# A change to a kernel

A Trainium2 kernel in raw Bass. Each change is traced through the code before it is run; then its result is given, and at the end why.

## The reference

~~~python
import numpy as np
import jax
import jax.numpy as jnp
def _softmax(x, axis=-1):
    return jax.nn.softmax(x, axis=axis)
def _gelu(x):
    return jax.nn.gelu(x, approximate=True)
def _silu(x):
    return jax.nn.silu(x)
def _sigmoid(x):
    return jax.nn.sigmoid(x)
def _layernorm(x, axis=-1, eps=1e-05):
    m = jnp.mean(x, axis=axis, keepdims=True)
    v = jnp.var(x, axis=axis, keepdims=True)
    return (x - m) / jnp.sqrt(v + eps)
def _scatter_add(tgt, idx, src, axis=0):
    return tgt.at[idx].add(src)
def _segment_sum(src, seg, n):
    return jax.ops.segment_sum(src, seg, n)
kernel_name = 'mk_seq_postln_d1_jaxref_r4_b8af93'
def setup_inputs(seed: int=0):
    np.random.seed(seed)
    _w = jnp.asarray
    def _L0_attn_setup():
        import jax, jax.numpy as jnp
        import numpy as np
        OFFSETS = sorted(set(range(0, 33)) | {48, 64, 96, 128, 192, 64, 96, 128, 192, 256, 384})
        B, N, D, H = (2, 512, 256, 16)
        HD = D // H
        def _shift(t, delta, n):
            if delta == 0:
                return t
            if delta >= n:
                return jnp.zeros_like(t)
            return jnp.pad(t[:, :, :n - delta], ((0, 0), (0, 0), (delta, 0), (0, 0)))
        key = jax.random.key(seed)
        ks = jax.random.split(key, 4)
        x = jax.random.normal(ks[0], (B, N, D), jnp.float32)
        Wqkv = jax.random.normal(ks[1], (D, 3 * D), jnp.float32) * D ** (-0.5)
        bqkv = jnp.zeros((3 * D,), jnp.float32)
        Wout = jax.random.normal(ks[2], (D, D), jnp.float32) * D ** (-0.5)
        bout = jnp.zeros((D,), jnp.float32)
        Wgate = jax.random.normal(ks[3], (D, D), jnp.float32) * D ** (-0.5)
        bgate = jnp.full((D,), 2.0, jnp.float32)
        alphas = np.linspace(0.2, 2.0, H, dtype=np.float32)
        deltas = np.log1p(np.asarray(OFFSETS, dtype=np.float32))
        pos_bias = jnp.asarray(-deltas[:, None] * alphas[None, :], jnp.float32)
        return dict(x=x, Wqkv=Wqkv, bqkv=bqkv, Wout=Wout, bout=bout, Wgate=Wgate, bgate=bgate, pos_bias=pos_bias)
    _L0_attn_in = _L0_attn_setup()
    def _L0_ffn_setup():
        import jax, jax.numpy as jnp
        import numpy as np
        B, T, C, E, K, CAP, H = (8, 512, 256, 8, 2, 1024, 1024)
        key = jax.random.key(seed)
        ks = jax.random.split(key, 6)
        s = 0.02
        return {'x': jax.random.normal(ks[0], (B, T, C), jnp.float32), 'rw1': s * jax.random.normal(ks[1], (C, H), jnp.float32), 'rb1': jnp.zeros((H,), jnp.float32), 'rw2': s * jax.random.normal(ks[2], (H, E), jnp.float32), 'rb2': jnp.zeros((E,), jnp.float32), 'ew1': s * jax.random.normal(ks[3], (E, C, H), jnp.float32), 'eb1': jnp.zeros((E, H), jnp.float32), 'ew2': s * jax.random.normal(ks[4], (E, H, C), jnp.float32), 'eb2': jnp.zeros((E, C), jnp.float32)}
    _L0_ffn_in = _L0_ffn_setup()
    _d = {'L0_attn_x': _L0_attn_in['x'], 'L0_attn_Wqkv': _L0_attn_in['Wqkv'], 'L0_attn_bqkv': _L0_attn_in['bqkv'], 'L0_attn_Wout': _L0_attn_in['Wout'], 'L0_attn_bout': _L0_attn_in['bout'], 'L0_attn_Wgate': _L0_attn_in['Wgate'], 'L0_attn_bgate': _L0_attn_in['bgate'], 'L0_attn_pos_bias': _L0_attn_in['pos_bias'], 'L0_ffn_rw1': _L0_ffn_in['rw1'], 'L0_ffn_rb1': _L0_ffn_in['rb1'], 'L0_ffn_rw2': _L0_ffn_in['rw2'], 'L0_ffn_rb2': _L0_ffn_in['rb2'], 'L0_ffn_ew1': _L0_ffn_in['ew1'], 'L0_ffn_eb1': _L0_ffn_in['eb1'], 'L0_ffn_ew2': _L0_ffn_in['ew2'], 'L0_ffn_eb2': _L0_ffn_in['eb2']}
    _x0 = _d['L0_attn_x']
    _d['L0_attn_x'] = jax.random.normal(jax.random.fold_in(jax.random.key(seed), 1), (16, 512, 256), dtype=_x0.dtype)
    del _x0
    return _d
def reference(L0_attn_x, L0_attn_Wqkv, L0_attn_bqkv, L0_attn_Wout, L0_attn_bout, L0_attn_Wgate, L0_attn_bgate, L0_attn_pos_bias, L0_ffn_rw1, L0_ffn_rb1, L0_ffn_rw2, L0_ffn_rb2, L0_ffn_ew1, L0_ffn_eb1, L0_ffn_ew2, L0_ffn_eb2):
    def _L0_attn_ref(x, Wqkv, bqkv, Wout, bout, Wgate, bgate, pos_bias):
        import jax, jax.numpy as jnp
        import numpy as np
        OFFSETS = sorted(set(range(0, 33)) | {48, 64, 96, 128, 192, 64, 96, 128, 192, 256, 384})
        B, N, D, H = (2, 512, 256, 16)
        HD = D // H
        def _shift(t, delta, n):
            if delta == 0:
                return t
            if delta >= n:
                return jnp.zeros_like(t)
            return jnp.pad(t[:, :, :n - delta], ((0, 0), (0, 0), (delta, 0), (0, 0)))
        b, n, d = x.shape
        scale = HD ** (-0.5)
        qkv = x @ Wqkv + bqkv
        q, k, v = jnp.split(qkv, 3, axis=-1)
        q = q.reshape(b, n, H, HD).transpose(0, 2, 1, 3)
        k = k.reshape(b, n, H, HD).transpose(0, 2, 1, 3)
        v = v.reshape(b, n, H, HD).transpose(0, 2, 1, 3)
        scores = jnp.stack([jnp.einsum('bhnd,bhnd->bhn', q, _shift(k, delta, n)) for delta in OFFSETS], axis=-1) * scale
        scores = scores + pos_bias.T[None, :, None, :]
        invalid = jnp.arange(n)[:, None] < jnp.asarray(OFFSETS)[None, :]
        scores = jnp.where(invalid[None, None], -jnp.inf, scores)
        alpha = jax.nn.softmax(scores, axis=-1)
        out = jnp.zeros_like(q)
        for i, delta in enumerate(OFFSETS):
            out = out + alpha[..., i:i + 1] * _shift(v, delta, n)
        flat = out.transpose(0, 2, 1, 3).reshape(b, n, d)
        gate = jax.nn.sigmoid(x @ Wgate + bgate)
        return flat * gate @ Wout + bout
    def _L0_ffn_ref(x, rw1, rb1, rw2, rb2, ew1, eb1, ew2, eb2):
        import jax, jax.numpy as jnp
        import numpy as np
        B, T, C, E, K, CAP, H = (8, 512, 256, 8, 2, 1024, 1024)
        Bx, Tx, Cx = x.shape
        N = Bx * Tx
        logits = jax.nn.relu(x @ rw1 + rb1) @ rw2 + rb2
        vals, ids = jax.lax.top_k(logits, K)
        probs = jax.nn.softmax(vals, axis=-1)
        ids_f = ids.reshape(N * K)
        probs_f = probs.reshape(N * K)
        xr = jnp.repeat(x.reshape(N, Cx), K, axis=0)
        m = jax.nn.one_hot(ids_f, E, dtype=jnp.int32)
        pos = jnp.cumsum(m, axis=0) - 1
        pos_tok = jnp.take_along_axis(pos, ids_f[:, None], axis=1)[:, 0]
        keep = (pos_tok < CAP).astype(x.dtype)
        pos_c = jnp.clip(pos_tok, 0, CAP - 1)
        disp = jnp.zeros((E, CAP, Cx), x.dtype).at[ids_f, pos_c].add(xr * keep[:, None])
        h = jax.nn.relu(jnp.einsum('enc,ech->enh', disp, ew1) + eb1[:, None, :])
        eo = jnp.einsum('enh,ehc->enc', h, ew2) + eb2[:, None, :]
        y = eo[ids_f, pos_c] * (probs_f * keep)[:, None]
        return y.reshape(Bx, Tx, K, Cx).sum(axis=2)
    x = L0_attn_x
    x = _layernorm(x + _L0_attn_ref(x, L0_attn_Wqkv, L0_attn_bqkv, L0_attn_Wout, L0_attn_bout, L0_attn_Wgate, L0_attn_bgate, L0_attn_pos_bias), axis=-1)
    x = _layernorm(x + _L0_ffn_ref(x, L0_ffn_rw1, L0_ffn_rb1, L0_ffn_rw2, L0_ffn_rb2, L0_ffn_ew1, L0_ffn_eb1, L0_ffn_ew2, L0_ffn_eb2), axis=-1)
    return x
_drawn_inputs = setup_inputs
def setup_inputs(seed=0):
    import zlib
    import numpy as np
    out = dict(_drawn_inputs(seed))
    spreads = {'L0_attn_bqkv': (0.0, 0.1),
     'L0_attn_bout': (0.0, 0.1),
     'L0_attn_bgate': (2.0, 0.6),
     'L0_ffn_rb1': (0.0, 0.1),
     'L0_ffn_rb2': (0.0, 0.1),
     'L0_ffn_eb1': (0.0, 0.422),
     'L0_ffn_eb2': (0.0, 0.1)}
    factors = {}
    for name, (base, spread) in spreads.items():
        noise = np.random.default_rng([zlib.crc32(name.encode()), seed]).standard_normal(out[name].shape)
        drawn = base * np.exp(spread * noise) if base else spread * noise
        out[name] = jnp.asarray(drawn.astype(out[name].dtype))
    for name, factor in factors.items():
        out[name] = (out[name] * factor).astype(out[name].dtype)
    return out
~~~

## The kernel

This version passes the check below. Parts that the changes do not touch are left out, as marked.

~~~python
import concourse.bass as bass
from concourse import mybir
from contextlib import ExitStack
FP32 = mybir.dt.float32
F16 = mybir.dt.float16
U32 = mybir.dt.uint32
I32 = mybir.dt.int32
ALU = mybir.AluOpType
ACT = mybir.ActivationFunctionType
AX = mybir.AxisListType
P = 128
B, N, D, H = 16, 512, 256, 16
HD = D // H
TILES = N // P
# ... lines 15 to 18 left out
FAR_STEP = 16
E, CAP, FF = 8, 1024, 1024
# ... lines 21 to 26 stand in the diff
NEG16 = -30000.0
DROPPED = 65536.0
PAIRS = H // 2
STACK = 64
MROW = 3 * HD
KST = MROW + 1
# ... lines 33 to 36 left out
CLEARINGS = 8
# ... lines 38 to 57 left out
POOL_HEADS = (0, 2, 3, 5, 9, 11, 13, 14)
# ... lines 59 to 61 left out
class Apart:
    def __init__(self, eng, passed):
        self.eng, self.passed = eng, passed
    def wait_ge(self, sem, value):
        self.eng.wait_ge(sem, value)
        if not isinstance(value, int):
            self.eng.sem_inc(self.passed, 1)
class Batch:
    def __init__(self, i, c, width=2):
        self.i, self.c, self.width = i, c, width
    def at(self, k, plus=0):
        v = k * self.c + plus
        return v if self.i is None else self.i * (self.width * k) + v
    def half(self, k, plus=0):
        v = k * (self.c // self.width) + plus
        return v if self.i is None else self.i * k + v
    @property
    def par(self):
        return self.c % self.width
    def shift(self, d):
        return Batch(self.i, self.c + d, self.width)
    def in_range(self):
        return self.i is not None or 0 <= self.c < B
def wait(eng, sem, value):
    if not isinstance(value, int) or value > 0:
        eng.wait_ge(sem, value)
# ... lines 88 to 108 left out
    bank, before = GP[FIRST_LOOP, stage, part, k]
    it = n.shift(-AHEAD[stage])
    return bank, it.at(GP_PER, before - FIRST_LOOP * GP_PER)
def run_iterations(eng, name, head, part, tail=None):
# ... lines 113 to 129 left out
    with eng.Fori(FIRST_LOOP // 2, (LAST_LOOP + 1) // 2) as i:
        one(Batch(i, 0))
        one(Batch(i, 1))
    for c in range(LAST_LOOP + 1, B + 2):
        one(Batch(None, c))
# ... lines 135 to 140 stand in the diff
    out_rows = out.rearrange("b n d -> (b n) d")
    def dram(name, shape, dt):
        return nc.dram_tensor(name, shape, dt, kind="Internal").ap()
    bias_vec = dram("bias_vec", (H, P, P + N), FP32)
    near_vec = dram("near_vec", (H, 32, 96), F16)
# ... lines 146 to 161 stand in the diff
def attention(nc, g):
    ctx = ExitStack()
    with ctx:
        def sb(name, shape, dt):
            return ctx.enter_context(nc.sbuf_tensor(name, shape, dt))
        def pb(name, shape, dt):
# ... lines 168 to 174 stand in the diff
        pos_bias = g["pos_bias"]
        score_bias = sb("score_bias", [P, 2, PAIRS, N], FP32)
# ... lines 177 to 186 left out
        wr2 = sb("wr2", [P, HT, 2 * E], F16)
        bqk = sb("bqk", [P, 4], FP32)
        bvg = sb("bvg", [P, 2 * D], FP32)
# ... lines 190 to 198 stand in the diff
        rows32 = sb("rows32", [P, 4, N], FP32)
        qk16 = sb("qk16", [P, 2, 4, N], F16)
        qs = [sb(f"qs{i}", [P, PAIRS, N], F16) for i in range(2)]
        ks = [sb(f"ks{i}", [P, PAIRS, N], F16) for i in range(2)]
# ... lines 203 to 216 left out
        stats = sb("stats", [P, TILES, 6], FP32)
        mv = sb("mv", [P, TILES, 2], FP32)
        veps = sb("veps", [P, TILES], FP32)
# ... lines 220 to 226 stand in the diff
        top = sb("top", [P, TILES, 8], FP32)
        topi = sb("topi", [P, TILES, 8], U32)
        topf = sb("topf", [P, TILES, 2], FP32)
        onehot = sb("onehot", [P, TILES, 2, E], FP32)
        chosen = sb("chosen", [P, TILES, E], F16)
        rpos = sb("rpos", [P, TILES, E], FP32)
        rover = sb("rover", [P, TILES, E], FP32)
# ... lines 234 to 240 stand in the diff
        gp = [pb(f"gp{i}", [P, 512], FP32) for i in range(GP_BANKS)]
        st = [pb(f"st{i}", [P, 512], FP32) for i in range(ST_BANKS)]
        opv = pb("opv", [P, 2, TILES, VW], FP32)
        setup(nc, g, locals())
        sp_passed, dve_passed, pool_passed = sem("sp_passed"), sem("dve_passed"), sem("pool_passed")
# ... lines 246 to 262 left out
        rstd_ready, y_ready = sem("rstd_ready"), sem("y_ready")
        yh_ready, yl_ready, y_stored = sem("yh_ready"), sem("yl_ready"), sem("y_stored")
        hid_lo = sem("hid_lo")
# ... lines 266 to 272 stand in the diff
            return gp[bank]
        def drained(eng, n, stage, part, k):
            bank, before = gp_slot(n, stage, part, k)
            eng.wait_ge(gp_drained[bank], before + 1)
# ... lines 277 to 286 left out
        def split_done(eng, n, h):
            mine = [g for g in range(H) if (g in POOL_HEADS) == (h in POOL_HEADS)]
# ... lines 289 to 296 left out
        block = ctx.enter_context(nc.Block())
        @block.sync
        def _(sync):
            sp = Apart(sync, sp_passed)
            def load_x(n):
                wait(sp, xh_ready, n.at(1))
                wait(sp, xl_ready, n.at(1))
                sync.dma_start(xin[:, :, :], g["x_rows"][bass.ds(n.at(N), N), :].rearrange("(t p) d -> p t d", p=P)).then_inc(x_loaded, 16)
            def head(n, h):
                if not n.in_range():
                    return
# ... lines 308 to 314 stand in the diff
                    if n.i is not None or n.c > 0:
                        drained(sp, n.shift(-1), "outp", "w", 1)
                    sync.dma_start(xres[:, :, :], g["x_rows"][bass.ds(n.at(N), N), :].rearrange("(t p) d -> p t d", p=P)).then_inc(xres_loaded, 16)
            def proj(n, part):
# ... lines 319 to 321 left out
                sp.wait_ge(qk_split, n.at(4, 2 * w + 2))
                if w == 0:
                    wait(sp, stack_in[n.par], n.half(192))
# ... lines 325 to 355 left out
            def load_tables():
                for e in range(2):
                    for half in range(2):
                        r = STACK * e + 32 * half
                        sync.dma_start(near_mask[r:r + 32, :, :], window(near_vec, e, 31, 32, 64)).then_inc(tables_in, 16)
                    for gg in range(2):
                        sync.dma_start(far_mask[STACK * e:STACK * e + 32, gg, :, :], window(far_vec, e, 31, 32, 32)).then_inc(tables_in, 16)
# ... lines 363 to 372 stand in the diff
                bank, before = gp_slot(n, stage, part, k)
                wait(pe, gp_drained[bank], before)
# ... lines 375 to 387 left out
            def scores(n, h):
                p, e = h // 2, h % 2
                rows = slice(STACK * e, STACK * e + KST)
# ... lines 391 to 438 left out
            def maxp(n, part):
# ... lines 440 to 453 left out
                for e in (range(2) if part[:4] == "near" else (int(part[3]) % 2,)):
# ... lines 455 to 457 left out
                    if part[:4] == "near":
                        i = int(part[4])
                        rows = slice(r0, r0 + (2 if i == 0 else 1) * 32)
# ... lines 461 to 542 left out
            def weights(n, h):
                bank, before = st_slot(n, h, 2)
                act.wait_ge(st_drained[bank], before + 1)
                wait(act, pv_done, n.at(H, h - 1))
                nc.scalar.activation(p16[:, h % 2, 0, :], sc[:, h % 2, :], ACT.Exp)
                nc.scalar.activation(sc[:, h % 2, :], sc[:, h % 2, :], ACT.Exp).then_inc(exp_ready, 1)
            def tail(it, k):
                if head_at(it, k):
                    weights(*head_at(it, k))
                if k % 2 == 1 and head_at(it, k - 2):
                    evacuate_values(*head_at(it, k - 2))
# ... lines 554 to 623 left out
        def _(dve):
# ... lines 625 to 717 left out
            def rank(n, part):
                RS = 12
                def step(k, instruction):
                    instruction.then_inc(r_step, 1)
                    (alone if k == 2 else dve).wait_ge(r_step, n.at(RS, k))
# ... lines 723 to 739 left out
                elif part == "c":
# ... lines 741 to 746 left out
                    nc.vector.reciprocal(rprob[:, :, 0], rdiff[:, :]).then_inc(w_step, 1)
                    dve.wait_ge(r_step, n.at(RS, 6))
                    nc.vector.tensor_scalar(rover[:, :, :], rpos[:, :, :], float(CAP), DROPPED, ALU.is_ge, ALU.mult).then_inc(r_step, 1)
                    gp_done(nc.vector.tensor_tensor(taken[:, :], bank[:, E * TILES:E * (TILES + 1)], taken[:, :], ALU.add), n, "rank", "c", 0)
                    dve.wait_ge(w_step, n.at(2, 2))
                    nc.vector.tensor_tensor(rprob[:, :, 1], rexp[:, :], rprob[:, :, 0], ALU.mult).then_inc(rprob_ready, 1)
                    dve.wait_ge(r_step, n.at(RS, 7))
                    step(8, nc.vector.tensor_tensor(rpos[:, :, :], rpos[:, :, :], rover[:, :, :], ALU.add))
                    step(9, nc.vector.tensor_tensor(rpos[:, :, :], rpos[:, :, :], expert_row[:, :, :], ALU.add))
# ... lines 756 to 769 stand in the diff
                last = nc.vector.memset(near_mask[STACK * e + 32:STACK * e + 64, :, 0:32], NEG16)
            last.then_inc(mask_ready, 1)
            run_iterations(dve, "dve", head, dict(proj=proj, maxp=maxp, gate0=gate, gate=gate, outp=outp, rout=rout, rank=rank))
        @block.gpsimd
        def _(gpsimd):
# ... lines 775 to 800 left out
            def rank(n, part):
                if part[0] == "s":
                    if part == "s0":
                        if n.i is None and n.c == 0:
                            pool.wait_ge(cleared, 16 * CLEARINGS)
                        pool.wait_ge(sidx_ready, n.at(1, 1))
                        pool.wait_ge(yh_ready, n.at(1, 1))
                        pool.wait_ge(yl_ready, n.at(1, 1))
                    t = int(part[1])
# ... lines 810 to 816 stand in the diff
                    nc.gpsimd.tensor_tensor(og16[:, 1, :, :].rearrange("q t d -> q (t d)"), og[:, :, :].rearrange("q a d -> q (a d)"),
                                            og16[:, 0, :, :].rearrange("q t d -> q (t d)"), ALU.subtract).then_inc(og_lo, 1)
# ... lines 819 to 823 left out
            pool.wait_ge(scattered, 128 * B)
def setup(nc, g, a):
    with ExitStack() as ctx:
        def sem(name):
            return ctx.enter_context(nc.semaphore(name))
        ident, zero_rows = g["ident"], a["y16"]
        bias_vec, near_vec, far_vec, disp, pos_bias = g["bias_vec"], g["near_vec"], g["far_vec"], g["disp"], g["pos_bias"]
# ... lines 831 to 847 left out
        loaded, stored = sem("setup_loaded"), sem("setup_stored")
        hi, lo = sem("setup_hi"), sem("setup_lo")
        base, vec_base, vec_done, biased = sem("setup_base"), sem("vec_base"), sem("vec_done"), sem("setup_biased")
# ... lines 851 to 858 left out
        with nc.Block() as block:
            @block.sync
            def _(sp):
                for dst, src in loads:
                    sp.dma_start(dst, src, allow_slow_non_contiguous=True).then_inc(loaded, 16)
                sp.wait_ge(vec_done, 1)
                for vec, copies, src in ((bias_vec, P, vec_b), (near_vec, 32, vec_n), (far_vec, 32, vec_f)):
                    sp.dma_start(vec, src.unsqueeze(1).to_broadcast([H, copies, vec.shape[2]])).then_inc(stored, 16)
                sp.wait_ge(stored, 48)
            @block.gpsimd
            def _(pool):
# ... lines 870 to 879 left out
                nc.gpsimd.affine_select(out=ident[:, :], in_=ident[:, :], compare_op=ALU.not_equal, fill=1.0,
                                        base=0, pattern=[[-1, P]], channel_multiplier=1)
                nc.gpsimd.affine_select(out=a["before_mat"][:, :], in_=a["before_mat"][:, :], compare_op=ALU.is_gt, fill=0.0,
                                        base=0, pattern=[[1, P]], channel_multiplier=-1).then_inc(base, 1)
                count += 1
                pool.wait_ge(base, count)
                for e in range(2):
                    r = STACK * e
                    for t, rows, c0, blocks in ((a["sel_rest"], slice(r, r + 32), 0, 4), (a["sel_first"], slice(r, r + 32), 32, 3),
                                                (a["sel_first"], slice(r + 32, r + 64), 0, 1)):
                        v = t[rows, c0:c0 + 32 * blocks].rearrange("r (b q) -> r b q", q=32)
                        nc.gpsimd.affine_select(out=v, in_=v, compare_op=ALU.not_equal, fill=1.0, base=0,
                                                pattern=[[0, blocks], [-1, 32]], channel_multiplier=1).then_inc(base, 1)
# ... lines 893 to 901 stand in the diff
                act.wait_ge(loaded, 16 * len(loads))
                for src, h, _ in splits:
                    nc.scalar.activation(h, src, ACT.Copy, scale=WS).then_inc(hi, 1)
                nc.scalar.mul(a["bqk"][:, 0:2], a["bqk"][:, 0:2], HD ** -0.5)
            @block.vector
            def _(dve):
# ... lines 908 to 928 left out
def experts(nc, g):
    ROWS = 512
    GROUPS = CAP // ROWS
    RT = ROWS // P
    with ExitStack() as ctx:
        def sb(name, shape, dt):
# ... lines 935 to 955 stand in the diff
        tr_full = [sem(f"tr_full{i}") for i in range(2)]
        tr_drained = [sem(f"tr_drained{i}") for i in range(2)]
# ... lines 958 to 964 stand in the diff
                step(Batch(None, c), 1)
            with eng.Fori(1, E // 2 - 1) as i:
                for c in range(2):
                    step(Batch(i, c), 0)
                    step(Batch(i, c), 1)
            for c in range(E - 2, E):
                step(Batch(None, c), 0)
                step(Batch(None, c), 1)
        def nxt(e, gr):
            return (e, 1) if gr == 0 else (e.shift(1), 0)
        def prev(e, gr):
            return (e, 0) if gr == 1 else (e.shift(-1), 1)
        def exists(e):
            return e.i is not None or 0 <= e.c < E
        with nc.Block() as block:
            @block.sync
            def _(sp):
                def load_w1(e):
                    wait(sp, w1_lo, e.at(1))
                    sp.dma_start(w1s[:, :, :], g["ew1"].rearrange("e (c p) n -> p (e c) n", p=P)[:, bass.ds(e.at(CT), CT), :]).then_inc(w1_in, 16)
                def load_w2(e):
                    wait(sp, w2_lo, e.at(1))
# ... lines 987 to 996 stand in the diff
                load_w2(Batch(None, 0))
                load_rows(Batch(None, 0), 1)
                sp.dma_start(b2[:, :, :].rearrange("p e d -> p (e d)"), g["eb2"].rearrange("e d -> (e d)").partition_broadcast(P)).then_inc(b2_in, 16)
                def step(e, gr):
# ... lines 1001 to 1012 stand in the diff
                    pe.wait_ge(rows_in[gr], e.at(16, 16))
                    for i in range(2):
                        wait(pe, tr_drained[i], e.at(2, gr))
# ... lines 1016 to 1049 left out
                def step(e, gr):
                    up_product(e, gr)
                    if exists(nxt(e, gr)[0]):
                        transposes(*nxt(e, gr))
                    if exists(prev(e, gr)[0]):
                        down_product(*prev(e, gr))
# ... lines 1056 to 1062 left out
            def _(act):
                alone = Apart(act, act_passed)
# ... lines 1065 to 1076 left out
                def step(e, gr):
                    wait(alone, dn_full, e.at(4, 2 * gr - 2))
                    for h in range(HT):
                        alone.wait_ge(up_full, e.at(16, 8 * gr + h + 1))
                        wait(alone, h_lo, e.at(16, 8 * gr + h - 1))
                        nc.scalar.activation(h16[:, gr, 0, h, :], up[h % 4][:, :], ACT.Relu, bias=g_b1(e, h), scale=1.0 / WS)
                        nc.scalar.activation(h32[:, h % 2, :], up[h % 4][:, :], ACT.Relu, bias=g_b1(e, h), scale=1.0 / WS).then_inc(up_drained, 1)
                    if exists(nxt(e, gr)[0]):
                        row_evacuation(act, nc.scalar.copy, 1, *nxt(e, gr))
                    if exists(e.shift(1)):
                        (split_w1 if gr == 0 else split_w2)(e.shift(1))
# ... lines 1088 to 1091 left out
            def _(dve):
                def split_w1(e):
                    dve.wait_ge(w1_hi, e.at(1, 1))
                    nc.vector.scalar_tensor_tensor(w1[e.par][:, 1, :, :], w1s[:, :, :], WS, w1[e.par][:, 0, :, :], ALU.mult, ALU.subtract).then_inc(w1_lo, 1)
# ... lines 1096 to 1112 stand in the diff
                    if exists(nxt(e, gr)[0]):
                        row_evacuation(dve, nc.vector.tensor_copy, 0, *nxt(e, gr))
                    if exists(e.shift(1)):
                        (split_w1 if gr == 0 else split_w2)(e.shift(1))
                    if exists(prev(e, gr)[0]):
                        down_evacuation(*prev(e, gr))
                run(dve, step)
                down_evacuation(Batch(None, E - 1), 1)
def combine(nc, g):
    BUFS = 4
    with ExitStack() as ctx:
        def sb(name, shape, dt):
# ... lines 1125 to 1226 stand in the diff
def kernel(**inputs):
    import numpy as _np
# ... lines 1229 to 1241 left out
~~~

## The check

Each version is built for the chip and then run in the instruction-level simulator with its race detector on. The run must end, and the outputs must be finite and agree with the reference within bounds. A version can fail by a data race, a semaphore race, a deadlock, NaN or inf, wrong values, a read of memory that it has not written, or a refusal by the build. The simulator fills memory that was never written with NaN and refuses most reads of bytes that still belong to an earlier tile. The race detector takes semaphore waits and drains, with what follows from them, as order. Queue order serves between TensorE's matmuls and transposes, except in the row-tile case below; on another engine it does not order a compute instruction's write after an earlier compute instruction's read, whatever the distance. It also counts as data races, when nothing orders them, two engines on one PSUM bank and 32-partition quadrant, reads included; two matmuls from different row tiles of one tiling mode into one bank and quadrant; and two Pool instructions in which different Q7 cores both read or both write the same 16 partitions, the cores being counted from each operand's start partition. A wait on an engine's compute instruction covers its earlier compute instructions. Most reads of SBUF or PSUM bytes last written under another tensor's name are refused, padding included.

## Change 1, to the kernel above

~~~diff
--- before.py
+++ after.py
@@ -21,6 +21,9 @@
 HT = FF // P
 TOK = B * N
 SLOTS = E * CAP
+TAIL = 8
+ROW = 2 * D + TAIL
+SPARE = N
 LN_EPS = 1e-5
 WS = 64.0
 NEG = -1e30
@@ -135,6 +138,8 @@
 def head_at(it, k):
     n = it.shift(k // H)
     return (n, k % H) if n.in_range() else None
+def tail(rows, dt):
+    return rows[:, :, 2 * D:ROW].bitcast(dt)
 def build(nc, x, Wqkv, bqkv, Wout, bout, Wgate, bgate, pos_bias,
           rw1, rb1, rw2, rb2, ew1, eb1, ew2, eb2, out):
     x_rows = x.rearrange("b n d -> (b n) d")
@@ -146,16 +151,14 @@
     far_vec = dram("far_vec", (H, 32, 64), F16)
     qk_dram = [dram(f"qk_dram{i}", (4, D, N), F16) for i in range(2)]
     m_dram = [dram(f"m_dram{i}", (H, N), F16) for i in range(2)]
-    xln = dram("xln", (TOK, D), FP32)
-    disp = dram("disp", (SLOTS, 2 * D), F16)
-    eo = dram("eo", (SLOTS, D), FP32)
+    xln = dram("xln", (TOK + SPARE, D), FP32)
+    disp = dram("disp", (SLOTS, ROW // 2), U32)
     outer = ExitStack()
     with outer:
         def keep(name, shape, dt):
             return outer.enter_context(nc.sbuf_tensor(name, shape, dt))
         ident = keep("ident", [P, P], F16)
-        gslot = keep("gslot", [P, TOK // P * 2], U32)
-        gweight = keep("gweight", [P, TOK // P * 2], FP32)
+        expert_id = keep("expert_id", [P, E], FP32)
         attention(nc, locals())
         experts(nc, locals())
         combine(nc, locals())
@@ -168,7 +171,7 @@
             return ctx.enter_context(nc.psum_tensor(name, shape, dt))
         def sem(name):
             return ctx.enter_context(nc.semaphore(name))
-        ident, gslot, gweight = g["ident"], g["gslot"], g["gweight"]
+        ident, expert_id = g["ident"], g["expert_id"]
         xln, disp, qk_dram = g["xln"], g["disp"], g["qk_dram"]
         m_dram = g["m_dram"]
         bias_vec, near_vec, far_vec = g["bias_vec"], g["near_vec"], g["far_vec"]
@@ -190,9 +193,9 @@
         bo = sb("bo", [P, D], FP32)
         br1 = sb("br1", [P, HT], FP32)
         br2 = sb("br2", [P, TILES, E], FP32)
-        expert_id = sb("expert_id", [P, E], FP32)
         expert_row = sb("expert_row", [P, TILES, E], FP32)
         taken = sb("taken", [P, E], FP32)
+        token_id = sb("token_id", [P, TILES], FP32)
         xin = sb("xin", [P, TILES, D], FP32)
         x16 = sb("x16", [P, 2, TILES, D], F16)
         featT = sb("featT", [P, 2, CT, N], F16)
@@ -220,7 +223,7 @@
         halfneg = sb("halfneg", [P, TILES], FP32)
         rstd = sb("rstd", [P, TILES], FP32)
         nmr = sb("nmr", [P, TILES], FP32)
-        y16 = sb("y16", [P, TILES, 2 * D], F16)
+        y16 = sb("y16", [P, TILES, ROW], F16)
         hid16 = sb("hid16", [P, 2, HT, N], F16)
         oden = sb("oden", [P, TILES * H, HD], FP32)
         lg = sb("lg", [P, TILES, E], FP32)
@@ -234,7 +237,6 @@
         rprod = sb("rprod", [P, TILES, 2, E], FP32)
         rslot = sb("rslot", [P, TILES, 2], FP32)
         sidx = sb("sidx", [P, TILES, 2], U32)
-        rkeep = sb("rkeep", [P, TILES, 2], FP32)
         rdiff = sb("rdiff", [P, TILES], FP32)
         rexp = sb("rexp", [P, TILES], FP32)
         rprob = sb("rprob", [P, TILES, 2], FP32)
@@ -266,7 +268,7 @@
         r_step, w_step, chosen_ready = sem("r_step"), sem("w_step"), sem("chosen_ready")
         diff_ready, rexp_ready, sidx_ready = sem("diff_ready"), sem("rexp_ready"), sem("sidx_ready")
         scattered, cleared = sem("scattered"), sem("cleared")
-        tables_in, mask_ready = sem("tables_in"), sem("mask_ready")
+        tables_in, mask_ready, spare_in = sem("tables_in"), sem("mask_ready"), sem("spare_in")
         def full(eng, n, stage, part, k):
             bank, before = gp_slot(n, stage, part, k)
             eng.wait_ge(gp_full[bank], before + 1)
@@ -308,7 +310,7 @@
                 if n.i is None and n.c == 0 and 1 <= h <= CLEARINGS:
                     rows = slice((h - 1) * SLOTS // CLEARINGS, h * SLOTS // CLEARINGS)
                     sync.dma_start(disp[rows, :].rearrange("(b p t) d -> p b (t d)", p=P, t=TILES),
-                                   y16[:, :, :].rearrange("p t d -> p (t d)").unsqueeze(1).to_broadcast([P, SLOTS // CLEARINGS // P // TILES, 2 * TILES * D])).then_inc(cleared, 16)
+                                   y16[:, :, :].rearrange("p t d -> p (t d)").bitcast(U32).unsqueeze(1).to_broadcast([P, SLOTS // CLEARINGS // P // TILES, TILES * ROW // 2])).then_inc(cleared, 16)
                 if h == 0 and n.shift(2).in_range() and not (n.i is None and n.c + 2 >= B):
                     load_x(n.shift(2))
                 if h == 9:
@@ -363,10 +365,12 @@
                 for e in range(2):
                     sync.dma_start(score_bias[:, e, :, :], window(bias_vec, e, P - 1, P, N)).then_inc(tables_in, 16)
             load_x(Batch(None, 0))
+            sync.dma_start(xln[TOK:TOK + SPARE, :], g["x_rows"][0:SPARE, :]).then_inc(spare_in, 16)
             load_tables()
             load_x(Batch(None, 1))
             run_iterations(sync, "sp", head, dict(proj=proj, maxp=maxp, outp=outp))
             sp.wait_ge(y_stored, 16 * B)
+            sp.wait_ge(spare_in, 16)
         @block.tensor
         def _(pe):
             def unit(n, stage, part, k):
@@ -756,14 +760,12 @@
                     step(10, nc.vector.tensor_tensor(rprod[:, :, :, :], onehot[:, :, :, :], rpos[:, :, :].unsqueeze(2).to_broadcast([P, TILES, 2, E]), ALU.mult))
                     step(11, nc.vector.tensor_reduce(rslot[:, :, :], rprod[:, :, :, :], AX.X, ALU.add))
                     wait(dve, scattered, n.at(128))
-                    nc.vector.tensor_copy(sidx[:, :, :], rslot[:, :, :]).then_inc(sidx_ready, 1)
-                    nc.vector.tensor_scalar(gslot[:, bass.ds(n.at(2 * TILES), 2 * TILES)], rslot[:, :, :].rearrange("q t k -> q (t k)"),
-                                            float(SLOTS - 1), None, ALU.min)
-                    nc.vector.tensor_scalar(rkeep[:, :, :], rslot[:, :, :], float(SLOTS), None, ALU.is_lt).then_inc(r_step, 1)
-                    dve.wait_ge(r_step, n.at(RS, 12))
+                    nc.vector.tensor_copy(sidx[:, :, :], rslot[:, :, :])
+                    nc.vector.tensor_copy(tail(y16, U32)[:, :, 0], token_id[:, :])
                     dve.wait_ge(rprob_ready, n.at(1, 1))
-                    nc.vector.tensor_tensor(gweight[:, bass.ds(n.at(2 * TILES), 2 * TILES)], rprob[:, :, :].rearrange("q t k -> q (t k)"),
-                                            rkeep[:, :, :].rearrange("q t k -> q (t k)"), ALU.mult)
+                    nc.vector.tensor_copy(tail(y16, FP32)[:, :, 1:3], rprob[:, :, :])
+                    nc.vector.tensor_copy(tail(y16, FP32)[:, :, 3], topf[:, :, 0]).then_inc(sidx_ready, 1)
+                    nc.vector.tensor_scalar(token_id[:, :], token_id[:, :], float(N), None, ALU.add).then_inc(r_step, 1)
             rprob_ready = sem("rprob_ready")
             dve.wait_ge(tables_in, 160)
             for e in range(2):
@@ -810,7 +812,7 @@
                     for k in range(2):
                         nc.gpsimd.indirect_dma_start(
                             out=disp[:, :], out_offset=bass.IndirectOffsetOnAxis(ap=sidx[:, t, k:k + 1], axis=0),
-                            in_=y16[:, t, :], in_offset=None, bounds_check=SLOTS - 1, oob_is_err=False).then_inc(scattered, 16)
+                            in_=y16[:, t, :].bitcast(U32), in_offset=None, bounds_check=SLOTS - 1, oob_is_err=False).then_inc(scattered, 16)
             def gate(n, part):
                 if part == "mul":
                     pool.wait_ge(og_hi, n.at(1, 1))
@@ -893,9 +895,11 @@
                         count += 1
                         pool.wait_ge(base, count)
                 for e in range(E):
-                    nc.gpsimd.memset(a["expert_id"][:, e:e + 1], float(e))
+                    nc.gpsimd.memset(g["expert_id"][:, e:e + 1], float(e))
                     nc.gpsimd.memset(a["expert_row"][:, :, e:e + 1], float(e * CAP))
                 nc.gpsimd.memset(a["taken"][:, :], 0.0)
+                nc.gpsimd.iota(a["token_id"][:, :], pattern=[[P, TILES]], base=0, channel_multiplier=1, allow_small_or_imprecise_dtypes=True)
+                nc.gpsimd.iota(tail(zero_rows, U32)[:, :, 0], pattern=[[1, TILES]], base=TOK, channel_multiplier=TILES)
                 nc.gpsimd.memset(a["halfneg"][:, :], -0.5)
             @block.scalar
             def _(act):
@@ -935,21 +939,25 @@
             return ctx.enter_context(nc.sbuf_tensor(name, shape, dt))
         def sem(name):
             return ctx.enter_context(nc.semaphore(name))
-        ident, disp, eo = g["ident"], g["disp"], g["eo"]
+        ident, disp, xln, expert_id = g["ident"], g["disp"], g["xln"], g["expert_id"]
         w1s, w2s = sb("w1s", [P, CT, FF], FP32), sb("w2s", [P, HT, D], FP32)
         w1 = [sb(f"w1_{i}", [P, 2, CT, FF], F16) for i in range(2)]
         w2 = [sb(f"w2_{i}", [P, 2, HT, D], F16) for i in range(2)]
         b1 = sb("b1", [P, E, HT], FP32)
         b2 = sb("b2", [P, E, D], FP32)
-        rows = sb("rows", [P, 2, RT, 2 * D], F16)
+        rows = sb("rows", [P, 2, RT, ROW], F16)
         rowsT = sb("rowsT", [P, 2, 2, CT, ROWS], F16)
         h32 = sb("h32", [P, 2, ROWS], FP32)
         h16 = sb("h16", [P, 2, 2, HT, ROWS], F16)
         y = sb("y", [P, 2, RT, D], FP32)
+        place = sb("place", [P, 2, RT], U32)
+        first = sb("first", [P, 2, RT], FP32)
+        second = sb("second", [P, 2, RT], FP32)
+        weight = sb("weight", [P, 2, RT], FP32)
         tr = [ctx.enter_context(nc.psum_tensor(f"tr{i}", [P, 512], FP32)) for i in range(2)]
         up = [ctx.enter_context(nc.psum_tensor(f"up{i}", [P, 512], FP32)) for i in range(4)]
         dn = [ctx.enter_context(nc.psum_tensor(f"dn{i}", [P, 512], FP32)) for i in range(2)]
-        act_passed = sem("experts_act_passed")
+        act_passed, pool_passed = sem("experts_act_passed"), sem("experts_pool_passed")
         b1_in, b2_in, w1_in, w2_in = sem("b1_in"), sem("b2_in"), sem("w1_in"), sem("w2_in")
         w1_hi, w1_lo, w2_hi, w2_lo = sem("w1_hi"), sem("w1_lo"), sem("w2_hi"), sem("w2_lo")
         rows_in = [sem(f"rows_in{i}") for i in range(2)]
@@ -958,7 +966,9 @@
         up_full, up_drained = sem("up_full"), sem("up_drained")
         h_lo = sem("h_lo")
         dn_full, dn_drained = sem("dn_full"), sem("dn_drained")
-        y_out = [sem(f"y_out{i}") for i in range(2)]
+        place_ready, w_part, w_ready = sem("place_ready"), sem("w_part"), sem("w_ready")
+        y_ready = sem("expert_y_ready")
+        y_added = [sem(f"y_added{i}") for i in range(2)]
         def run(eng, step):
             for c in range(2):
                 step(Batch(None, c), 0)
@@ -987,10 +997,9 @@
                     sp.dma_start(w2s[:, :, :], g["ew2"].rearrange("e (c p) n -> p (e c) n", p=P)[:, bass.ds(e.at(HT), HT), :]).then_inc(w2_in, 16)
                 def load_rows(e, gr):
                     wait(sp, tr_full[1], e.at(2, gr - 1))
-                    sp.dma_start(rows[:, gr, :, :], disp[bass.ds(e.at(CAP, gr * ROWS), ROWS), :].rearrange("(t p) d -> p t d", p=P)).then_inc(rows_in[gr], 16)
-                def store(e, gr):
-                    sp.wait_ge(dn_drained, e.at(4, 2 * gr + 2))
-                    sp.dma_start(eo[bass.ds(e.at(CAP, gr * ROWS), ROWS), :].rearrange("(t p) d -> p t d", p=P), y[:, gr, :, :]).then_inc(y_out[gr], 16)
+                    wait(sp, w_ready, e.at(2, gr - 1))
+                    wait(sp, place_ready, e.at(2, gr - 1))
+                    sp.dma_start(rows[:, gr, :, :].bitcast(U32), disp[bass.ds(e.at(CAP, gr * ROWS), ROWS), :].rearrange("(t p) d -> p t d", p=P)).then_inc(rows_in[gr], 16)
                 load_rows(Batch(None, 0), 0)
                 load_w1(Batch(None, 0))
                 sp.dma_start(b1[:, :, :], g["eb1"].rearrange("e (h p) -> p e h", p=P), allow_slow_non_contiguous=True).then_inc(b1_in, 16)
@@ -1001,12 +1010,32 @@
                     if exists(e.shift(1)):
                         (load_w1 if gr == 0 else load_w2)(e.shift(1))
                         load_rows(e.shift(1), gr)
+                run(sp, step)
+            @block.gpsimd
+            def _(gpsimd):
+                pool = Apart(gpsimd, pool_passed)
+                def places(e, gr):
+                    pool.wait_ge(rows_in[gr], e.at(16, 16))
+                    wait(pool, y_added[gr], e.at(16 * RT))
+                    nc.gpsimd.tensor_copy(place[:, gr, :], tail(rows[:, gr, :, :], U32)[:, :, 0]).then_inc(place_ready, 1)
+                def add(e, gr):
+                    if gr == 0:
+                        for i in range(2):
+                            wait(pool, y_added[i], e.at(16 * RT))
+                    pool.wait_ge(y_ready, e.at(2, gr + 1))
+                    pool.wait_ge(place_ready, e.at(2, gr + 1))
+                    for t in range(RT):
+                        nc.gpsimd.indirect_dma_start(out=xln[:, :], out_offset=bass.IndirectOffsetOnAxis(ap=place[:, gr, t:t + 1], axis=0),
+                                                     in_=y[:, gr, t, :], in_offset=None, bounds_check=TOK + SPARE - 1, oob_is_err=True,
+                                                     compute_op=ALU.add).then_inc(y_added[gr], 16)
+                def step(e, gr):
+                    places(e, gr)
                     if exists(prev(e, gr)[0]):
-                        store(*prev(e, gr))
-                run(sp, step)
-                store(Batch(None, E - 1), 1)
+                        add(*prev(e, gr))
+                run(gpsimd, step)
+                add(Batch(None, E - 1), 1)
                 for i in range(2):
-                    sp.wait_ge(y_out[i], 16 * E)
+                    pool.wait_ge(y_added[i], 16 * RT * E)
             @block.tensor
             def _(pe):
                 def transposes(e, gr):
@@ -1096,17 +1125,34 @@
                 def split_w2(e):
                     dve.wait_ge(w2_hi, e.at(1, 1))
                     nc.vector.scalar_tensor_tensor(w2[e.par][:, 1, :, :], w2s[:, :, :], WS, w2[e.par][:, 0, :, :], ALU.mult, ALU.subtract).then_inc(w2_lo, 1)
+                def weights(e, gr):
+                    dve.wait_ge(rows_in[gr], e.at(16, 16))
+                    mine = expert_id[:, bass.ds(e.at(1), 1)].to_broadcast([P, RT])
+                    kept = tail(rows[:, gr, :, :], FP32)
+                    nc.vector.tensor_tensor(first[:, gr, :], kept[:, :, 3], mine, ALU.is_equal)
+                    nc.vector.tensor_tensor(second[:, gr, :], kept[:, :, 3], mine, ALU.not_equal).then_inc(w_part, 1)
+                    dve.wait_ge(w_part, e.at(4, 2 * gr + 1))
+                    nc.vector.tensor_tensor(first[:, gr, :], first[:, gr, :], kept[:, :, 1], ALU.mult)
+                    nc.vector.tensor_tensor(second[:, gr, :], second[:, gr, :], kept[:, :, 2], ALU.mult).then_inc(w_part, 1)
+                    dve.wait_ge(w_part, e.at(4, 2 * gr + 2))
+                    nc.vector.tensor_tensor(weight[:, gr, :], first[:, gr, :], second[:, gr, :], ALU.add).then_inc(w_ready, 1)
                 def down_evacuation(e, gr):
                     for u in range(2):
                         dve.wait_ge(dn_full, e.at(4, 2 * gr + u + 1))
-                        wait(dve, y_out[gr], e.at(16))
+                        wait(dve, y_added[gr], e.at(16 * RT))
                         nc.vector.scalar_tensor_tensor(y[:, gr, 2 * u:2 * u + 2, :], dn[u][:, :].rearrange("p (t d) -> p t d", t=2), 1.0 / WS,
                                                        b2[:, bass.ds(e.at(1), 1), :].to_broadcast([P, 2, D]), ALU.mult, ALU.add).then_inc(dn_drained, 1)
+                    dve.wait_ge(dn_drained, e.at(4, 2 * gr + 2))
+                    dve.wait_ge(w_ready, e.at(2, gr + 1))
+                    for t in range(RT):
+                        last = nc.vector.tensor_scalar(y[:, gr, t, :], y[:, gr, t, :], weight[:, gr, t:t + 1], None, ALU.mult)
+                    last.then_inc(y_ready, 1)
                 row_evacuation(dve, nc.vector.tensor_copy, 0, Batch(None, 0), 0)
                 split_w1(Batch(None, 0))
                 split_w2(Batch(None, 0))
                 dve.wait_ge(b2_in, 16)
                 def step(e, gr):
+                    weights(e, gr)
                     for h in range(HT):
                         dve.wait_ge(up_drained, e.at(16, 8 * gr + h + 1))
                         nc.vector.tensor_tensor(h16[:, gr, 1, h, :], h32[:, h % 2, :], h16[:, gr, 0, h, :], ALU.subtract).then_inc(h_lo, 1)
@@ -1125,102 +1171,74 @@
             return ctx.enter_context(nc.sbuf_tensor(name, shape, dt))
         def sem(name):
             return ctx.enter_context(nc.semaphore(name))
-        gslot, gweight, xln, eo = g["gslot"], g["gweight"], g["xln"], g["eo"]
-        K2 = 2 * TILES
-        idx, wt = sb("idx", [P, BUFS, K2], U32), sb("wt", [P, BUFS, K2], FP32)
+        xln = g["xln"]
         res = sb("res", [P, BUFS, TILES, D], FP32)
-        got = sb("got", [P, BUFS, K2, D], FP32)
         stats, mv = sb("stats2", [P, BUFS, TILES, 6], FP32), sb("mv2", [P, BUFS, TILES, 2], FP32)
         veps, halfneg = sb("veps2", [P, BUFS, TILES], FP32), sb("halfneg2", [P, TILES], FP32)
-        rstd = sb("rstd2", [P, BUFS, TILES], FP32)
+        rstd, nmr = sb("rstd2", [P, BUFS, TILES], FP32), sb("nmr2", [P, BUFS, TILES], FP32)
         res_in = [sem(f"res_in{i}") for i in range(BUFS)]
-        got_in = [sem(f"got_in{i}") for i in range(BUFS)]
         stored = [sem(f"stored{i}") for i in range(BUFS)]
-        idx_ready, half_ready = sem("idx_ready"), sem("half_ready")
-        dve_passed, pool_passed = sem("combine_dve_passed"), sem("combine_pool_passed")
-        wt_ready, added, c_stats, c_var, c_veps, c_rstd, c_done = (sem(s) for s in ("wt_ready", "added", "c_stats", "c_var", "c_veps", "c_rstd", "c_done"))
-        def run(eng, step):
-            for c in range(BUFS):
-                step(Batch(None, c, BUFS))
-            with eng.Fori(1, B // BUFS - 1) as i:
-                for c in range(BUFS):
-                    step(Batch(i, c, BUFS))
-            for c in range(B - BUFS, B + 2):
-                step(Batch(None, c, BUFS))
+        half_ready = sem("half_ready")
+        c_stats, c_var, c_veps, c_rstd, c_nmr, c_done = (sem(s) for s in ("c_stats", "c_var", "c_veps", "c_rstd", "c_nmr", "c_done"))
         def rows_of(t, n):
-            return t[bass.ds(n.at(N), N), :].rearrange("(t p) d -> p t d", p=P)
+            return t[n * N:(n + 1) * N, :].rearrange("(t p) d -> p t d", p=P)
         with nc.Block() as block:
             @block.sync
             def _(sp):
                 def load(n):
-                    wait(sp, stored[n.par], n.half(16))
-                    sp.dma_start(res[:, n.par, :, :], rows_of(xln, n)).then_inc(res_in[n.par], 16)
+                    b = n % BUFS
+                    if n >= BUFS:
+                        sp.wait_ge(stored[b], 16 * (n // BUFS))
+                    sp.dma_start(res[:, b, :, :], rows_of(xln, n)).then_inc(res_in[b], 16)
                 def store(n):
-                    sp.wait_ge(c_done, n.at(TILES, TILES))
-                    sp.dma_start(rows_of(g["out_rows"], n), res[:, n.par, :, :]).then_inc(stored[n.par], 16)
-                def step(n):
-                    if n.shift(-2).in_range():
-                        store(n.shift(-2))
-                    if n.i is not None or n.c + 2 < B:
-                        load(n.shift(2))
-                for c in range(2):
-                    load(Batch(None, c, BUFS))
-                run(sp, step)
-                for i in range(BUFS):
-                    sp.wait_ge(stored[i], 16 * (B // BUFS))
+                    b = n % BUFS
+                    sp.wait_ge(c_done, TILES * (n + 1))
+                    sp.dma_start(rows_of(g["out_rows"], n), res[:, b, :, :]).then_inc(stored[b], 16)
+                for n in range(BUFS - 1):
+                    load(n)
+                for n in range(B):
+                    if n >= 1:
+                        store(n - 1)
+                    if n + BUFS - 1 < B:
+                        load(n + BUFS - 1)
+                store(B - 1)
+                for b in range(BUFS):
+                    sp.wait_ge(stored[b], 16 * (B // BUFS))
             @block.gpsimd
-            def _(gpsimd):
-                pool = Apart(gpsimd, pool_passed)
+            def _(pool):
                 nc.gpsimd.memset(halfneg[:, :], -0.5).then_inc(half_ready, 1)
                 pool.wait_ge(half_ready, 1)
-                def inverse_deviation(n):
-                    wait(pool, c_rstd, n.at(1))
-                    pool.wait_ge(c_var, n.at(TILES, TILES))
-                    nc.gpsimd.tensor_scalar(veps[:, n.par, :], mv[:, n.par, :, 1], LN_EPS, 0.0, ALU.add, ALU.max).then_inc(c_veps, 1)
-                    pool.wait_ge(c_veps, n.at(1, 1))
-                    nc.gpsimd.tensor_tensor(rstd[:, n.par, :], veps[:, n.par, :], halfneg[:, :], ALU.pow).then_inc(c_rstd, 1)
-                def step(n):
-                    if n.in_range():
-                        wait(pool, added, n.at(K2, -(BUFS - 1) * K2))
-                        nc.gpsimd.tensor_copy(idx[:, n.par, :], gslot[:, bass.ds(n.at(K2), K2)]).then_inc(idx_ready, 1)
-                        pool.wait_ge(idx_ready, n.at(1, 1))
-                        for k in range(K2):
-                            nc.gpsimd.indirect_dma_start(out=got[:, n.par, k, :], out_offset=None, in_=eo[:, :],
-                                                         in_offset=bass.IndirectOffsetOnAxis(ap=idx[:, n.par, k:k + 1], axis=0)).then_inc(got_in[n.par], 16)
-                    if n.shift(-2).in_range():
-                        inverse_deviation(n.shift(-2))
-                run(gpsimd, step)
+                for n in range(B):
+                    b = n % BUFS
+                    pool.wait_ge(c_var, TILES * (n + 1))
+                    if n >= BUFS:
+                        pool.wait_ge(c_done, TILES * (n - BUFS + 1))
+                    nc.gpsimd.tensor_scalar(veps[:, b, :], mv[:, b, :, 1], LN_EPS, 0.0, ALU.add, ALU.max).then_inc(c_veps, 1)
+                    nc.gpsimd.tensor_scalar(nmr[:, b, :], mv[:, b, :, 0], -1.0, 0.0, ALU.mult, ALU.add).then_inc(c_veps, 1)
+                    pool.wait_ge(c_veps, 2 * n + 2)
+                    nc.gpsimd.tensor_tensor(rstd[:, b, :], veps[:, b, :], halfneg[:, :], ALU.pow).then_inc(c_rstd, 1)
+                    pool.wait_ge(c_rstd, n + 1)
+                    nc.gpsimd.tensor_tensor(nmr[:, b, :], nmr[:, b, :], rstd[:, b, :], ALU.mult).then_inc(c_nmr, 1)
             @block.vector
             def _(dve):
-                alone = Apart(dve, dve_passed)
-                def normalise(n):
-                    dve.wait_ge(c_rstd, n.at(1, 1))
+                for n in range(B):
+                    b = n % BUFS
+                    dve.wait_ge(res_in[b], 16 * (n // BUFS + 1))
                     for t in range(TILES):
-                        nc.vector.tensor_scalar(res[:, n.par, t, :], res[:, n.par, t, :], mv[:, n.par, t, 0:1], rstd[:, n.par, t:t + 1],
-                                                ALU.subtract, ALU.mult).then_inc(c_done, 1)
-                def add(n):
-                    nc.vector.tensor_copy(wt[:, n.par, :], gweight[:, bass.ds(n.at(K2), K2)]).then_inc(wt_ready, 1)
-                    dve.wait_ge(wt_ready, n.at(1, 1))
-                    dve.wait_ge(res_in[n.par], n.half(16, 16))
-                    dve.wait_ge(got_in[n.par], n.half(16 * K2, 16 * K2))
-                    for k in range(2):
-                        for t in range(TILES):
-                            if k:
-                                dve.wait_ge(added, n.at(K2, t + 1))
-                            nc.vector.scalar_tensor_tensor(res[:, n.par, t, :], got[:, n.par, 2 * t + k, :], wt[:, n.par, 2 * t + k:2 * t + k + 1],
-                                                           res[:, n.par, t, :], ALU.mult, ALU.add).then_inc(added, 1)
+                        nc.vector.bn_stats(stats[:, b, t, :], res[:, b, t, :]).then_inc(c_stats, 1)
+                    dve.wait_ge(c_stats, TILES * (n + 1))
+                    if n >= BUFS:
+                        dve.wait_ge(c_nmr, n - BUFS + 1)
                     for t in range(TILES):
-                        dve.wait_ge(added, n.at(K2, TILES + t + 1))
-                        nc.vector.bn_stats(stats[:, n.par, t, :], res[:, n.par, t, :]).then_inc(c_stats, 1)
-                    alone.wait_ge(c_stats, n.at(TILES, TILES))
+                        nc.vector.bn_aggr(mv[:, b, t, :], stats[:, b, t, :]).then_inc(c_var, 1)
+            @block.scalar
+            def _(act):
+                for n in range(B):
+                    b = n % BUFS
+                    act.wait_ge(c_nmr, n + 1)
                     for t in range(TILES):
-                        nc.vector.bn_aggr(mv[:, n.par, t, :], stats[:, n.par, t, :]).then_inc(c_var, 1)
-                def step(n):
-                    if n.in_range():
-                        add(n)
-                    if n.shift(-2).in_range():
-                        normalise(n.shift(-2))
-                run(dve, step)
+                        nc.scalar.activation(res[:, b, t, :], res[:, b, t, :], ACT.Identity, bias=nmr[:, b, t:t + 1],
+                                             scale=rstd[:, b, t:t + 1]).then_inc(c_done, 1)
 _INS = ["x", "Wqkv", "bqkv", "Wout", "bout", "Wgate", "bgate", "pos_bias"]
 _FFN = ["rw1", "rb1", "rw2", "rb2", "ew1", "eb1", "ew2", "eb2"]
 _NAMES = [f"L0_attn_{n}" for n in _INS] + [f"L0_ffn_{n}" for n in _FFN]
~~~

### Trace

1. Hunks in order.
   - Constants: `TAIL = 8`, `ROW = 520`, `SPARE = 512`. A module-level `tail(rows, dt)` views the last 16 bytes of a row.
   - DRAM: `xln` grows by 512 rows, `disp` becomes [8192, 260] U32, `eo` goes.
   - SBUF: `gslot`, `gweight` and `rkeep` go; `expert_id` moves outward; `token_id` is new; `y16` widens.
   - SP: the clearing DMA is reshaped; `spare_in` fills the spare rows.
   - DVE rank "c": new tail copies, and `token_id` advances by N.
   - Setup: two iotas.
   - Experts: new `place`, `first`, `second`, `weight`; Pool accumulates `y` into `xln`.
   - Combine: a straight loop, with ACT normalising.

2. Shapes. `tail(y16, U32)` is [128, 4, 4], since 8 halves make 4 words. One clearing covers 1024 rows, so b = 2, and each partition holds 4·520/2 = 1040 words, which equals `TILES * ROW // 2`. The scatter moves `y16[:, t, :].bitcast(U32)`, 260 words, into rows of 260. These agree. The name `tail` inside the ACT function is local to it, so the DVE rank and setup reach the module function on the printed lines.

3. Setup iotas. Is `token_id` written under its name before it is read? `iota(a["token_id"]...)` writes 128·t + p, matching the "(t p)" row order. The other iota writes TOK + 4p + t into word 0 of the tail of each row of `y16`, and the cleared slot s therefore receives TOK + (s mod 512), within the spare rows. The zeroing of `y16` is in left-out lines; the printed `pool.wait_ge(base, count)` waits stand ahead of this iota.

4. Rank "c", slots of `y16`. `wait(dve, scattered, n.at(128))` covers 8 scatters of 16, so the tail of the previous batch has been read before it is overwritten. Pool's `sidx_ready` wait now rides on the last tail copy, which covers `sidx`, the token word and the two probabilities. The order of DVE's tail write after the clearing DMA's read for batch 0 rests on a wait at the `y16` writers, in left-out lines.

5. Rank "c", `token_id`. The DVE sequence for one batch is:
   - `tensor_copy(tail(y16, U32)[:, :, 0], token_id[:, :])`, a read without an increment;
   - `dve.wait_ge(rprob_ready, n.at(1, 1))`;
   - `tensor_copy(... rprob ...)`;
   - `tensor_copy(... topf ...).then_inc(sidx_ready, 1)`;
   - `tensor_scalar(token_id[:, :], token_id[:, :], float(N), None, ALU.add).then_inc(r_step, 1)`, a write of the same 16 bytes per partition.

   Is the write ordered after the first copy's read? The only wait between them is on `rprob_ready`. Its increment sits on the earlier `tensor_tensor(rprob[:, :, 1], ...)`, issued before steps 8 to 11. For batch 0 the wait asks for 1 and that product alone supplies it; for batch 5 it asks for 6 likewise. It covers nothing issued after that product, so the copy that reads `token_id` is outside it. DVE does not wait on `sidx_ready` here, and the removed lines took away `dve.wait_ge(r_step, n.at(RS, 12))`. Two copies stand between, but the check does not let distance on the Vector queue order a write after a read. The pair is unordered in every batch.

6. The other direction across batches: the next batch's copy reads the value written by the add. The add makes `r_step` 12n + 12, and the next batch waits for `n.at(RS, k)`, at least 12(n+1) + 1, ahead of its copy. That read is ordered. The count of 12 per batch is kept by this increment.

7. Experts, DVE. `first` and `second` are written with `w_part`, waited at 4e + 2gr + 1, multiplied in place, waited at 4e + 2gr + 2, then summed into `weight`. Rewriting `weight[:, gr]` for e+1 follows the scaling of `y` by (e, gr), and the `w_part` waits of that later call cover the scaling. `y` is drained, `dn_drained` is waited at 4e + 2gr + 2, then scaled; its rewriting waits `y_added[gr]` at 64e. Those close.

8. Experts, loads and Pool. `load_rows(e, gr)` waits `w_ready` and `place_ready` at 2e + gr − 1, exactly the completion of (e−1, gr). `places` waits `y_added[gr]` at 64e, and those adds were issued at an earlier Pool step: (e−1, 0) at step (e−1, 1), (e−1, 1) at step (e, 0). No cycle shows in the first trips, a middle one, or the trailing `add(Batch(None, 7), 1)`.

9. Accumulating rows. The Trainium skill's DMA page says an accumulate beside another access of the same bytes can lose a write and needs a wait on the earlier one. Between experts, `gr == 0` waits for both `y_added`. Within one expert a token appears once, since its two experts differ. Empty slots are different: group 0 and group 1 both map to spare rows s mod 512, and for the last expert, e = 7, the trailing `add(e, 1)` does not wait for `add(e, 0)`. This collides only if that expert gets fewer than 512 tokens, with zeros added, and those rows are never output. It is data-dependent; the average demand is 2048 per expert against 1024 slots.

10. Combine. DVE's `mv` rewrite waits `c_nmr` at n − 3; Pool's `nmr` and `rstd` rewrites wait `c_done` at 4(n − 3); loads wait `stored`. `stats` is rewritten after an earlier `c_stats` wait that covers its reader. ACT writes `res` after the chain from `c_stats`. The final adds are waited for before the block ends, so `xln` reads are settled.

11. Space and build. In attention, `y16` gains 64 bytes per partition, against 1 KiB of `gslot` and `gweight` freed. In experts only small tiles are new. All new operands are SBUF or DRAM, and the accumulating DMA is issued from GpSimd, where the skill places accumulation.

12. Ranking. The write of `token_id` after an unordered read on DVE is met in batch 0 and needs no particular schedule or routing. The spare-row overlap comes later and depends on routing. Numerically the change looks sound, so the forecast is a data race report on `token_id`.

Verdict before the run: it fails with a data race (chance of passing: 10 in 100).

### Result

The version passed the check. It also gave the right result on a Trainium2 chip.

## Why change 1 passed

A near version produced NaN or inf:

~~~text
NonfiniteError: y16 has 9 nan elements, 0.013521634615384616%
~~~

From that version to this one:

~~~diff
--- before.py
+++ after.py
@@ -153,5 +153,5 @@
     m_dram = [dram(f"m_dram{i}", (H, N), F16) for i in range(2)]
     xln = dram("xln", (TOK + SPARE, D), FP32)
-    disp = dram("disp", (SLOTS, ROW), F16)
+    disp = dram("disp", (SLOTS, ROW // 2), U32)
     outer = ExitStack()
     with outer:
@@ -311,5 +311,5 @@
                     rows = slice((h - 1) * SLOTS // CLEARINGS, h * SLOTS // CLEARINGS)
                     sync.dma_start(disp[rows, :].rearrange("(b p t) d -> p b (t d)", p=P, t=TILES),
-                                   y16[:, :, :].rearrange("p t d -> p (t d)").unsqueeze(1).to_broadcast([P, SLOTS // CLEARINGS // P // TILES, TILES * ROW])).then_inc(cleared, 16)
+                                   y16[:, :, :].rearrange("p t d -> p (t d)").bitcast(U32).unsqueeze(1).to_broadcast([P, SLOTS // CLEARINGS // P // TILES, TILES * ROW // 2])).then_inc(cleared, 16)
                 if h == 0 and n.shift(2).in_range() and not (n.i is None and n.c + 2 >= B):
                     load_x(n.shift(2))
@@ -813,5 +813,5 @@
                         nc.gpsimd.indirect_dma_start(
                             out=disp[:, :], out_offset=bass.IndirectOffsetOnAxis(ap=sidx[:, t, k:k + 1], axis=0),
-                            in_=y16[:, t, :], in_offset=None, bounds_check=SLOTS - 1, oob_is_err=False).then_inc(scattered, 16)
+                            in_=y16[:, t, :].bitcast(U32), in_offset=None, bounds_check=SLOTS - 1, oob_is_err=False).then_inc(scattered, 16)
             def gate(n, part):
                 if part == "mul":
@@ -1000,5 +1000,5 @@
                     wait(sp, w_ready, e.at(2, gr - 1))
                     wait(sp, place_ready, e.at(2, gr - 1))
-                    sp.dma_start(rows[:, gr, :, :], disp[bass.ds(e.at(CAP, gr * ROWS), ROWS), :].rearrange("(t p) d -> p t d", p=P)).then_inc(rows_in[gr], 16)
+                    sp.dma_start(rows[:, gr, :, :].bitcast(U32), disp[bass.ds(e.at(CAP, gr * ROWS), ROWS), :].rearrange("(t p) d -> p t d", p=P)).then_inc(rows_in[gr], 16)
                 load_rows(Batch(None, 0), 0)
                 load_w1(Batch(None, 0))
~~~

The riskiest place is the raw tail carried in a float16 row. `in_=y16[:, t, :].bitcast(U32)` with `disp` as U32 keeps it right: 260 integer words are moved, with no float to test.

The near version scattered `in_=y16[:, t, :]` as F16. Its message gives 9 NaN at 0.013521634615384616%, which makes 66560 elements, or 128·520: one scatter slice. A float16 is NaN when its exponent bits are all ones and its mantissa is nonzero, 2·1023 of 65536 patterns. Token numbers below 8192 and small expert numbers give finite halves. The low halves of 256 FP32 probabilities would give about 8 NaN by chance, so they are the likely source. The load into `rows` would have read the same halves (not run). The deciding rule, from the message, is that a DMA source is tested for nonfinite values in the dtype of the view that the DMA reads through; `y16` itself is declared F16 in both versions. Harm on a chip from the F16 form was not run.

The `token_id` pair stands: no printed wait separates its read from `tensor_scalar(token_id[:, :], token_id[:, :], ...)`, yet no race was reported. The passing kernel has the like on ACT: `activation(p16[:, h % 2, 0, :], sc[:, h % 2, :], ACT.Exp)`, then `activation(sc[:, h % 2, :], sc[:, h % 2, :], ACT.Exp)`. Likely an in-place update behind a read is accepted; the check's stated rule does not say so.

The trace in hindsight. Step 5 went wrong: "The pair is unordered in every batch" was taken as a near-certain report. Its wait values are right, but it applied the worded rule without comparing the passing code. `weights` on ACT reads `sc[:, h % 2, :]` and overwrites it in place in the next instruction, with no wait between, and that kernel passes. The printed pair warned against certainty before the run. The stated rule and the result disagree here; which property exempts the pair is not shown.

Step 2 checked that 260 words agree but never asked why the views are U32, and so missed the real risk, raw bits read as float16.

Step 9's overlap of `add(e, 0)` and `add(e, 1)` on spare rows, for the last expert, is still in the passing version. It needs the last expert to have fewer than 512 tokens; the token counts of the checked input are not shown, so whether the run met it is not known. Step 12 ranked the wrong place first.

To carry over. When integers or FP32 values are packed into a float16 row, check that every DMA touching the row views it as an integer dtype. Before calling a same-engine in-place update behind a read a certain race, look for the same pair in the passing kernel.
